# A change to a kernel

A Trainium2 kernel in Tile for eight cores. Each change is traced through the code before it is run; then its result is given, and at the end why.

## The inputs

From the reference program:

~~~python
kernel_name = 'mk_adj_resnorm_d1_adj_r2_dffa20'
_drawn_inputs = setup_float32
def setup_float32(seed: int=0):
    np.random.seed(seed)
    _w = jnp.asarray
    def _rec_inputs():
        import jax
        import jax.numpy as jnp
        _gk = jax.random.key(0)
        x = -0.0002928 + 1 * jax.random.normal(jax.random.fold_in(_gk, 1), (8192, 128), jnp.float32)
        _w = (1.0 + jnp.arange(8192, dtype=jnp.float32)) ** (-0.5)
        _w = _w / _w.mean()
        _pij = jnp.clip(0.000976562 * _w[:, None] * _w[None, :], 0.0, 1.0)
        _a = jax.random.uniform(jax.random.fold_in(_gk, 2), (8192, 8192)) < _pij
        _a = jnp.logical_or(_a, jnp.eye(8192, dtype=bool))
        _af = _a.astype(jnp.float32)
        _af = _af * jax.random.uniform(jax.random.fold_in(_gk, 3), (8192, 8192), jnp.float32, 0.05, 6.10351e-05)
        adj = _af
        return (x, adj)
    x, adj = _rec_inputs()
    def _L0_gnn_setup():
        import jax, jax.numpy as jnp
        import numpy as np
        N_NODES = 8192
        D_FEAT = 128
        key = jax.random.key(0)
        k1, k2, k3, k4 = jax.random.split(key, 4)
        X = jax.random.normal(k1, (N_NODES, D_FEAT), dtype=jnp.float32)
        A_hat = jax.random.uniform(k2, (N_NODES, N_NODES), dtype=jnp.float32) / N_NODES
        w = jax.random.uniform(k3, (N_NODES,), dtype=jnp.float32)
        W_agg = jax.random.normal(k4, (D_FEAT, D_FEAT), dtype=jnp.float32) / np.sqrt(D_FEAT)
        return {'X': X, 'A_hat': A_hat, 'w': w, 'W_agg': W_agg}
    _L0_gnn_all = _L0_gnn_setup()
    _L0_gnn_in = {k: v for k, v in _L0_gnn_all.items() if k in ('w', 'W_agg')}
    del _L0_gnn_all
    return {'x': x, 'adj': adj, 'L0_gnn_w': _L0_gnn_in['w'], 'L0_gnn_W_agg': _L0_gnn_in['W_agg']}
def setup_float32(seed=0):
    import zlib
    import numpy as np
    out = dict(_drawn_inputs(seed))
    spreads = {}
    factors = {}
    for name, (base, spread) in spreads.items():
        noise = np.random.default_rng([zlib.crc32(name.encode()), seed]).standard_normal(out[name].shape)
        drawn = base * np.exp(spread * noise) if base else spread * noise
        out[name] = jnp.asarray(drawn.astype(out[name].dtype))
    for name, factor in factors.items():
        out[name] = (out[name] * factor).astype(out[name].dtype)
    return out
def setup_inputs():
    return {k: jnp.asarray(v).astype(jnp.bfloat16) for k, v in setup_float32(0).items()}
~~~

## The kernel

This version passes the check below.

~~~python
import concourse.bass as bass
import concourse.tile as tile
from concourse import mybir
from concourse.libnrt import (
    PhysicalAddress,
    get_dma_mask_from_physical,
    logical_to_physical_core_id,
)
FP32 = mybir.dt.float32
BF16 = mybir.dt.bfloat16
ALU = mybir.AluOpType
ACTF = mybir.ActivationFunctionType
ENG = mybir.EngineType
N_CORES = 8
N = 8192
D = 128
HALF = N // 2
PAIR_ROWS = 2048
EPS = 1e-5
class Chunk:
    def __init__(self, name, off, n):
        self.name, self.off, self.n = name, off, n
        self.own, self.p = n // 2, n // 4
class Direct:
    def __init__(self, name, off, n):
        self.name, self.off, self.n, self.k = name, off, n, n // 32
SHARED = [Chunk("a0", 0, 512), Chunk("a1", 512, 512), Chunk("a2", 1024, 512), Chunk("b", 1536, 384)]
DIRECT = [Direct("d0", 1920, 96), Direct("d1", 2016, 32)]
D_OFF = DIRECT[0].off
D_ROWS = PAIR_ROWS - D_OFF
def input_shard_spec():
    return {"adj": (("core_a", "core_b"), "hbm")}
def route(arm, rank):
    lead = arm.logical - arm.logical % N_CORES
    target = logical_to_physical_core_id(lead + rank, arm.node_id_4, trn_type="TRN2")
    mask = get_dma_mask_from_physical(arm.pa.phys, target)
    return PhysicalAddress.from_phys(target), mask
def arrivals(arm, ranks):
    lead = arm.logical - arm.logical % N_CORES
    total = 0
    for r in ranks:
        src = logical_to_physical_core_id(lead + r, arm.node_id_4, trn_type="TRN2")
        total += get_dma_mask_from_physical(src, arm.pa.phys).bit_count()
    return total
def kernel(tc: tile.TileContext, ins: dict, outs: list) -> None:
    nc = tc.nc
    with (
        tc.sbuf_pool(name="const", bufs=1) as cpool,
        tc.sbuf_pool(name="araw", bufs=20) as apool,
        tc.sbuf_pool(name="work", bufs=3) as work,
        tc.sbuf_pool(name="tp", bufs=3) as tpool,
        tc.psum_pool(name="pagg", bufs=3) as pagg,
        tc.psum_pool(name="pout", bufs=2) as pout,
        tc.psum_pool(name="psig", bufs=1) as psig,
    ):
        part = {
            c.name: cpool.tile([128, c.own], BF16, name=f"part_{c.name}") for c in SHARED
        }
        recv = {
            c.name: cpool.tile([c.p, N_CORES, 2, D], BF16, name=f"recv_{c.name}") for c in SHARED
        }
        for d in DIRECT:
            recv[d.name] = cpool.tile([128, 2, 4, d.n], BF16, name=f"recv_{d.name}")
            nc.vector.memset(recv[d.name][:], 0.0)
        shared = [t[:] for t in part.values()] + [t[:] for t in recv.values()]
        with (
            tc.collective(
                replica_groups=[list(range(N_CORES))],
                shared_outs=shared,
                sems=2 * len(SHARED) + len(DIRECT),
            ) as cc,
            tc.manual_schedule(
                engines={ENG.DVE, ENG.PE, ENG.Activation, ENG.SP, ENG.Pool}
            ),
        ):
            Body(tc, cc, ins, outs[0], part, recv, cpool, apool, work, tpool, pagg, pout, psig).run()
class Body:
    def __init__(self, tc, cc, ins, out, part, recv, cpool, apool, work, tpool, pagg, pout, psig):
        self.tc, self.nc, self.cc = tc, tc.nc, cc
        self.ins, self.out, self.part, self.recv = ins, out, part, recv
        self.cpool, self.apool, self.work, self.tpool = cpool, apool, work, tpool
        self.pagg, self.pout, self.psig = pagg, pout, psig
        names = [c.name for c in SHARED]
        self.xsem = {n: cc.sems[i] for i, n in enumerate(names)}
        gathered = names + [d.name for d in DIRECT]
        self.gsem = {n: cc.sems[len(names) + i] for i, n in enumerate(gathered)}
        self.hooks = []
        self.y, self.mv, self.rs = {}, {}, {}
    def setup(self):
        nc, cpool = self.nc, self.cpool
        x, w, wagg = self.ins["x"], self.ins["L0_gnn_w"], self.ins["L0_gnn_W_agg"]
        pid = nc.partition_id()
        h = pid & 1
        pair = nc.s_assert_within(pid >> 1, 0, 3)
        self.h, self.is0 = h, pid == 0
        self.x_sb = [cpool.tile([128, 16, D], BF16, name=f"x_sb{m}") for m in range(2)]
        x_half = x[bass.ds(h * HALF, HALF), :].rearrange("(q m r u) f -> m q r (u f)", q=4, m=2, r=32)
        for m in range(2):
            nc.scalar.dma_start(self.x_sb[m][:], x_half[m])
        x2row = x[:, :].rearrange("(q k) f -> q (k f)", k=2)
        w2row = w[:].rearrange("(q k) -> q k", k=2)
        base = pair * (PAIR_ROWS // 2) + h
        na = SHARED[0].p * 3
        w_row = cpool.tile([1, D_ROWS], BF16, name="w_row")
        nc.gpsimd.dma_start(
            w_row[:], w[bass.ds(pair * PAIR_ROWS + D_OFF, D_ROWS)].unsqueeze(0)
        )
        b = SHARED[3]
        wo_a = cpool.tile([128, 3, 2], BF16, name="wo_a")
        wo_b = cpool.tile([b.p, 1, 2], BF16, name="wo_b")
        wo_d = {d.name: cpool.tile([128, d.k], BF16, name=f"wo_{d.name}") for d in DIRECT}
        xo_a = cpool.tile([128, 3, 2 * D], BF16, name="xo_a")
        xo_b = cpool.tile([b.p, 1, 2 * D], BF16, name="xo_b")
        xo_d = {d.name: cpool.tile([128, d.k, D], BF16, name=f"xo_{d.name}") for d in DIRECT}
        w_sb = self.w_sb = cpool.tile([D, D], BF16, name="w_sb")
        with nc.allow_non_contiguous_dma(reason="per-row scalars"):
            nc.gpsimd.dma_start(
                wo_a[:], w2row[bass.ds(base, na, step=2)].rearrange("(s p) k -> p s k", s=3)
            )
            nc.gpsimd.dma_start(wo_b[:, 0], w2row[bass.ds(base + b.off // 2, b.p, step=2)])
            for d in DIRECT:
                nc.gpsimd.dma_start(
                    wo_d[d.name][:],
                    bass.AP(tensor=w, offset=d.off, ap=[[PAIR_ROWS, 4], [d.k, 32], [1, d.k]]),
                )
        nc.gpsimd.dma_start(w_sb[:], wagg[:, :])
        nc.gpsimd.dma_start(
            xo_a[:], x2row[bass.ds(base, na, step=2)].rearrange("(s p) c -> p s c", s=3)
        )
        nc.gpsimd.dma_start(xo_b[:, 0], x2row[bass.ds(base + b.off // 2, b.p, step=2)])
        for d in DIRECT:
            nc.gpsimd.dma_start(
                xo_d[d.name][:],
                bass.AP(
                    tensor=x, offset=d.off * D, ap=[[PAIR_ROWS * D, 4], [d.k * D, 32], [1, d.k * D]]
                ),
            )
        eps_sb = self.eps_sb = cpool.tile([128, 1], FP32, name="eps_sb")
        nc.gpsimd.memset(eps_sb[:], EPS)
        ones = cpool.tile([1, 128], BF16, name="ones")
        nc.gpsimd.memset(ones[:], 1.0)
        sg_a = cpool.tile([128, 3, 2], FP32, name="sg_a")
        sg_b = cpool.tile([b.p, 1, 2], FP32, name="sg_b")
        nc.scalar.activation(sg_a[:], wo_a[:], ACTF.Sigmoid)
        nc.scalar.activation(sg_b[:], wo_b[:], ACTF.Sigmoid)
        sn_a = cpool.tile([128, 3, 2], FP32, name="sn_a")
        sn_b = cpool.tile([b.p, 1, 2], FP32, name="sn_b")
        nc.scalar.activation(sn_a[:], wo_a[:], ACTF.Sigmoid, scale=-1.0)
        nc.scalar.activation(sn_b[:], wo_b[:], ACTF.Sigmoid, scale=-1.0)
        sn_d = {d.name: cpool.tile([128, d.k], FP32, name=f"sn_{d.name}") for d in DIRECT}
        for d in DIRECT:
            nc.scalar.activation(sn_d[d.name][:], wo_d[d.name][:], ACTF.Sigmoid, scale=-1.0)
        pw = self.psig.tile([128, D_ROWS], FP32, name="pw")
        nc.tensor.matmul(pw[:], lhsT=ones[:], rhs=w_row[:], start=True, stop=True)
        self.s_bc = cpool.tile([128, D_ROWS], FP32, name="s_bc")
        nc.scalar.activation(self.s_bc[:], pw[:], ACTF.Sigmoid)
        warm = cpool.tile([128, 1], FP32, name="warm")
        nc.scalar.activation(warm[:], eps_sb[:], ACTF.Sqrt)
        self.sg, self.x2 = {}, {}
        for i, c in enumerate(SHARED):
            if c is b:
                xo, sn, self.sg[c.name] = xo_b[:, 0], sn_b[:, 0], sg_b[:, 0]
            else:
                xo, sn, self.sg[c.name] = xo_a[:, i], sn_a[:, i], sg_a[:, i]
            self.keep(c.name, c.p, 2, xo.rearrange("p (k f) -> p k f", k=2), sn)
        for d in DIRECT:
            self.keep(d.name, 128, d.k, xo_d[d.name][:], sn_d[d.name][:])
        self.yo = {c.name: self.cpool.tile([c.p, 2, D], BF16, name=f"yo_{c.name}") for c in SHARED}
        for d in DIRECT:
            self.yo[d.name] = self.cpool.tile([128, d.k, D], BF16, name=f"yo_{d.name}")
    def keep(self, name, p, k, xo, sn):
        nc = self.nc
        nc.gpsimd.tensor_scalar(sn, sn, 1.0, None, ALU.add)
        x2 = self.cpool.tile([p, k, D], FP32, name=f"x2_{name}")
        for j in range(k):
            nc.gpsimd.tensor_scalar(x2[:, j], xo[:, j], sn[:, j : j + 1], None, ALU.mult)
        self.x2[name] = x2
    def swap(self, c, agp):
        for arm in self.tc.SwitchCoreId([ENG.Pool], n=512):
            rank = arm.logical % N_CORES
            pa, mask = route(arm, rank ^ 1)
            self.cc.remote_dma(
                self.part[c.name][:], agp[:, 1 - rank % 2],
                remote_sem=self.xsem[c.name],
                pid=pa.pnc, routing_id=pa.rid, dma_engine_mask=mask,
            )
            self.cc.wait_inc(
                self.xsem[c.name], arrivals(arm, [rank ^ 1]), acquire=[self.part[c.name][:]]
            )
    def gather(self, name, src, slot):
        dst = self.recv[name]
        for arm in self.tc.SwitchCoreId([ENG.Pool], n=512):
            rank = arm.logical % N_CORES
            pa, mask = route(arm, 0)
            self.cc.remote_dma(
                slot(dst, rank), src,
                remote_sem=self.gsem[name],
                pid=pa.pnc, routing_id=pa.rid, dma_engine_mask=mask,
            )
            if rank == 0:
                self.cc.wait_inc(
                    self.gsem[name], arrivals(arm, range(N_CORES)), acquire=[dst[:]]
                )
    def load(self, src, cols):
        raw = self.apool.tile([128, cols], BF16, name="raw", tag=f"raw{cols}",
                              bufs=20 if cols == 1024 else 2)
        self.nc.sync.dma_start(raw[:], src)
        return raw
    def transpose(self, dst, raw, ms):
        pairs = raw[:].bitcast(FP32).rearrange("p (m r b) -> p m b r", m=ms, r=32)
        flat = dst.rearrange("p t c e -> p (t c e)").bitcast(FP32)
        self.nc.vector.transpose(flat.rearrange("p (m b c) -> p m b c", m=ms, b=8), pairs)
    def unit(self, off, n, pieces=1):
        nc, g = self.nc, n // 32
        adj = self.ins["adj"]
        nt, cols = 32 // pieces, 1024 // pieces
        ps = self.pagg.tile([128, 128], FP32, name="ps")
        for m in range(pieces):
            t_sb = self.tpool.tile([128, g, nt // 2, 32, 2], BF16, name="t_sb",
                                   tag=f"t{g}_{pieces}", bufs=3 if g == 4 else pieces)
            for i in range(g):
                src = adj[off + 32 * i : off + 32 * i + 32, :].rearrange("c (q m) -> q c m", q=4)
                raw = self.load(src[:, :, m * cols : (m + 1) * cols], cols)
                self.transpose(t_sb[:, i], raw, 2 // pieces)
                self.groups += 1.0 / pieces
                self.run_hooks()
            for tt in range(nt):
                t = m * nt + tt
                nc.tensor.matmul(
                    ps[:, :n], lhsT=self.x_sb[t // 16][:, t % 16],
                    rhs=t_sb[:, :, tt // 2, :, tt % 2],
                    start=(t == 0), stop=(t == 31),
                )
        return ps
    def run_hooks(self):
        while self.hooks and self.hooks[0][0] <= self.groups:
            self.hooks.pop(0)[1]()
    def at(self, lag, fn):
        self.hooks.append((self.groups + lag, fn))
        self.hooks.sort(key=lambda e: e[0])
    def project(self, c, agp):
        nc, p = self.nc, c.p
        po = self.pout.tile([128, 2, D], FP32, name="po")
        for k in range(2):
            mine = agp[:, bass.ds(self.h, 1), :].rearrange("f o (p k) -> f (o k) p", k=2)[:, k]
            nc.tensor.matmul(po[:p, k], lhsT=mine, rhs=self.w_sb[:], start=True, stop=False)
            other = self.part[c.name][:].rearrange("f (p k) -> f k p", k=2)[:, k]
            nc.tensor.matmul(po[:p, k], lhsT=other, rhs=self.w_sb[:], start=False, stop=True)
        z = self.work.tile([128, 2, D], FP32, name="z")
        for k in range(2):
            nc.scalar.activation(
                z[:p, k], po[:p, k], ACTF.Relu, scale=self.sg[c.name][:, k : k + 1]
            )
        self.y[c.name] = z
    def stats(self, name, p, k):
        nc = self.nc
        y = self.y[name]
        st = self.work.tile([128, 3, 6], FP32, name="st")
        mv = self.work.tile([128, 3, 2], FP32, name="mv")
        rs = self.work.tile([128, 3], FP32, name="rs")
        for j in range(k):
            nc.vector.bn_stats(st[:p, j], y[:p, j])
        for j in range(k):
            nc.vector.bn_aggr(mv[:p, j], st[:p, j])
        nc.scalar.activation(rs[:p, :k], mv[:p, :k, 1], ACTF.Sqrt, bias=self.eps_sb[:p])
        self.mv[name], self.rs[name] = mv, rs
    def shared_stats(self, c):
        z = self.y[c.name]
        self.nc.vector.tensor_tensor(z[: c.p], z[: c.p], self.x2[c.name][:], ALU.add)
        self.stats(c.name, c.p, 2)
    def normalise(self, name, p, k):
        nc = self.nc
        mv, rs, y = self.mv[name], self.rs[name], self.y[name]
        nb = self.work.tile([128, 3], FP32, name="nb")
        nc.vector.reciprocal(rs[:p, :k], rs[:p, :k])
        nc.vector.scalar_tensor_tensor(
            nb[:p, :k], mv[:p, :k, 0], -1.0, rs[:p, :k], ALU.mult, ALU.mult
        )
        for j in range(k):
            nc.scalar.activation(
                self.yo[name][:, j], y[:p, j], ACTF.Identity,
                bias=nb[:p, j : j + 1], scale=rs[:p, j : j + 1],
            )
    def shared_finish(self, c):
        self.normalise(c.name, c.p, 2)
        self.gather(c.name, self.yo[c.name][:], lambda dst, r: dst[:, r])
    def shared_chunk(self, c, lags):
        agp = self.work.tile([128, 2, c.own], BF16, name="agp", tag=f"agp{c.n}", bufs=2)
        for s in range(c.n // 128):
            ps = self.unit(c.off + 128 * s, 128)
            self.nc.scalar.copy(
                agp[:, :, 64 * s : 64 * s + 64].rearrange("f h (p k) -> f p h k", k=2),
                ps[:].rearrange("f (p h k) -> f p h k", h=2, k=2),
            )
        self.swap(c, agp)
        self.last_agp = agp
        for lag, fn in zip(
            lags,
            (lambda: self.project(c, agp), lambda: self.shared_stats(c), lambda: self.shared_finish(c)),
        ):
            self.at(lag, fn)
    def direct_evac(self, d, ps):
        ag = self.work.tile([128, d.n], BF16, name=f"ag_{d.name}", bufs=1)
        o = d.off - D_OFF
        self.nc.vector.tensor_tensor(
            ag[:], ps[:, : d.n], self.s_bc[:, o : o + d.n], ALU.mult
        )
        self.gather(d.name, ag[:], lambda dst, r: dst[:, r % 2, r // 2])
    def direct_project(self, d):
        nc = self.nc
        po = self.pout.tile([128, d.k, D], FP32, name=f"po_{d.name}", bufs=1)
        for b in range(d.k):
            for hh in range(2):
                lhsT = self.recv[d.name][:, hh].rearrange("f q (i k) -> f k (q i)", k=d.k)[:, b]
                nc.tensor.matmul(
                    po[:, b], lhsT=lhsT, rhs=self.w_sb[:],
                    start=(hh == 0), stop=(hh == 1),
                )
        self.po_d = getattr(self, "po_d", {})
        self.po_d[d.name] = po
    def direct_stats(self, d):
        y = self.work.tile([128, d.k, D], FP32, name=f"y_{d.name}", bufs=1)
        self.nc.vector.scalar_tensor_tensor(
            y[:], self.po_d[d.name][:], 0.0, self.x2[d.name][:], ALU.max, ALU.add
        )
        self.y[d.name] = y
        self.stats(d.name, 128, d.k)
    def direct_last(self, d):
        nc = self.nc
        mv, rs, y = self.mv[d.name], self.rs[d.name], self.y[d.name]
        nc.vector.reciprocal(rs[:, : d.k], rs[:, : d.k])
        for j in range(d.k):
            nc.vector.tensor_scalar(
                self.yo[d.name][:, j], y[:, j], mv[:, j, 0:1], rs[:, j : j + 1],
                ALU.subtract, ALU.mult,
            )
    def store_shared(self, c):
        dst = bass.AP(
            tensor=self.out, offset=c.off * D,
            ap=[[4 * D, c.p], [PAIR_ROWS * D, 4], [1, 4 * D]],
        )
        src = self.recv[c.name][:].rearrange("p (q h) k f -> p q (h k f)", h=2)
        self.nc.sync.dma_start(dst, src, cond=self.is0)
    def store_direct(self, d):
        dst = bass.AP(
            tensor=self.out, offset=d.off * D,
            ap=[[PAIR_ROWS * D, 4], [d.k * D, 32], [1, d.k * D]],
        )
        self.nc.sync.dma_start(
            dst, self.yo[d.name][:].rearrange("p k f -> p (k f)"), cond=self.is0
        )
    def run(self):
        self.groups = 0.0
        self.setup()
        a0, a1, a2, b = SHARED
        d0, d1 = DIRECT
        for c in (a0, a1):
            self.shared_chunk(c, (8, 10, 11))
        self.shared_chunk(a2, (8, 10, 11))
        self.shared_chunk(b, (99, 99, 99))
        self.hooks = []
        agp_b = self.last_agp
        ps0 = self.unit(d0.off, d0.n)
        ps1 = self.unit(d1.off, d1.n, 2)
        self.direct_evac(d0, ps0)
        self.direct_evac(d1, ps1)
        self.project(b, agp_b)
        self.shared_stats(b)
        self.direct_project(d0)
        self.direct_project(d1)
        self.shared_finish(b)
        self.direct_stats(d0)
        self.normalise(d0.name, 128, d0.k)
        self.direct_stats(d1)
        self.direct_last(d1)
        for c in SHARED:
            self.store_shared(c)
        self.store_direct(d0)
        self.store_direct(d1)
~~~

## The check

Each version is built for the chip and then run in the instruction-level simulator with its race detector on. The run must end, and the outputs must be finite and agree with the reference within bounds. A version can fail by a data race, a semaphore race, a deadlock, NaN or inf, wrong values, a read of memory that it has not written, or a refusal by the build. The simulator fills memory that was never written with NaN and refuses most reads of bytes that still belong to an earlier tile. Tile gives a tile its slot at its first write; tiles of one tag take their slots in the order in which the code first writes them, while other ready work may be reordered; a deadlock over slots is found when the kernel is built. The race detector takes semaphore waits and drains, with what follows from them, as order. Queue order serves between TensorE's matmuls and transposes, except in the row-tile case below; on another engine it does not order a compute instruction's write after an earlier compute instruction's read, whatever the distance. It also counts as data races, when nothing orders them, two engines on one PSUM bank and 32-partition quadrant, reads included; two matmuls from different row tiles of one tiling mode into one bank and quadrant; and two Pool instructions in which different Q7 cores both read or both write the same 16 partitions, the cores being counted from each operand's start partition. A wait on an engine's compute instruction covers its earlier compute instructions. Most reads of SBUF or PSUM bytes last written under another tensor's name are refused, padding included.

## Change 1, to the kernel above

~~~diff
--- before.py
+++ after.py
@@ -203,24 +203,28 @@
                 )
     def load(self, src, cols):
         raw = self.apool.tile([128, cols], BF16, name="raw", tag=f"raw{cols}",
-                              bufs=20 if cols == 1024 else 2)
+                              bufs=7 if cols == 1024 else 2)
         self.nc.sync.dma_start(raw[:], src)
         return raw
+    def group_src(self, row):
+        return self.ins["adj"][row : row + 32, :].rearrange("c (q m) -> q c m", q=4)
     def transpose(self, dst, raw, ms):
         pairs = raw[:].bitcast(FP32).rearrange("p (m r b) -> p m b r", m=ms, r=32)
         flat = dst.rearrange("p t c e -> p (t c e)").bitcast(FP32)
         self.nc.vector.transpose(flat.rearrange("p (m b c) -> p m b c", m=ms, b=8), pairs)
     def unit(self, off, n, pieces=1):
         nc, g = self.nc, n // 32
-        adj = self.ins["adj"]
         nt, cols = 32 // pieces, 1024 // pieces
         ps = self.pagg.tile([128, 128], FP32, name="ps")
         for m in range(pieces):
             t_sb = self.tpool.tile([128, g, nt // 2, 32, 2], BF16, name="t_sb",
                                    tag=f"t{g}_{pieces}", bufs=3 if g == 4 else pieces)
             for i in range(g):
-                src = adj[off + 32 * i : off + 32 * i + 32, :].rearrange("c (q m) -> q c m", q=4)
-                raw = self.load(src[:, :, m * cols : (m + 1) * cols], cols)
+                if self.early:
+                    raw = self.early.pop(0)
+                else:
+                    src = self.group_src(off + 32 * i)
+                    raw = self.load(src[:, :, m * cols : (m + 1) * cols], cols)
                 self.transpose(t_sb[:, i], raw, 2 // pieces)
                 self.groups += 1.0 / pieces
                 self.run_hooks()
@@ -334,13 +338,13 @@
                 self.yo[d.name][:, j], y[:, j], mv[:, j, 0:1], rs[:, j : j + 1],
                 ALU.subtract, ALU.mult,
             )
-    def store_shared(self, c):
+    def store_shared(self, c, queue):
         dst = bass.AP(
             tensor=self.out, offset=c.off * D,
             ap=[[4 * D, c.p], [PAIR_ROWS * D, 4], [1, 4 * D]],
         )
         src = self.recv[c.name][:].rearrange("p (q h) k f -> p q (h k f)", h=2)
-        self.nc.sync.dma_start(dst, src, cond=self.is0)
+        queue.dma_start(dst, src, cond=self.is0)
     def store_direct(self, d):
         dst = bass.AP(
             tensor=self.out, offset=d.off * D,
@@ -351,12 +355,13 @@
         )
     def run(self):
         self.groups = 0.0
+        self.early = [self.load(self.group_src(32 * i), 1024) for i in range(4)]
         self.setup()
         a0, a1, a2, b = SHARED
         d0, d1 = DIRECT
         for c in (a0, a1):
-            self.shared_chunk(c, (8, 10, 11))
-        self.shared_chunk(a2, (8, 10, 11))
+            self.shared_chunk(c, (10, 12, 13))
+        self.shared_chunk(a2, (10, 12, 13))
         self.shared_chunk(b, (99, 99, 99))
         self.hooks = []
         agp_b = self.last_agp
@@ -373,7 +378,8 @@
         self.normalise(d0.name, 128, d0.k)
         self.direct_stats(d1)
         self.direct_last(d1)
-        for c in SHARED:
-            self.store_shared(c)
+        for c in (a0, a1, a2):
+            self.store_shared(c, self.nc.sync)
+        self.store_shared(b, self.nc.scalar)
         self.store_direct(d0)
         self.store_direct(d1)
~~~

### Trace

1. Hunks in order.
 - `load`: tag `raw1024` falls from 20 slots to 7; `raw512` stays at 2.
 - `group_src`: a new helper that returns 32 rows of `adj` as [4, 32, 2048].
 - `unit`: takes a tile from `self.early` while the list is not empty, otherwise loads as before.
 - `store_shared`: gains a `queue` argument.
 - `run`, top: four loads before `setup()`.
 - `run`, chunks: lags of a0, a1 and a2 go from (8, 10, 11) to (10, 12, 13).
 - `run`, end: stores of a0, a1, a2 stay on `nc.sync`; the store of b moves to `nc.scalar`.

2. Slots of `raw1024`. Can seven slots lock with four taken early? The four early loads are the first writes and take slots 0 to 3. Unit 0 of a0 has g = 4, so `self.early.pop(0)` runs at i = 0, 1, 2, 3 and the list is then empty. Unit 1 loads groups 4, 5, 6 into slots 4, 5, 6; group 7 needs slot 0, which group 0's transpose frees. That transpose depends only on its own load and on a `t_sb` slot. In the middle, group 30 takes slot 30 % 7 = 2 after group 23's transpose. Last, d0 has g = 3, groups 60, 61, 62; group 62 goes to slot 6 after group 55. On SP every load waits on an older DVE transpose, and no DVE transpose waits on a later load. No cycle arises here, and the space needed shrinks.

3. Do the early tiles hold the right rows? `self.group_src(32 * i)` gives rows 0, 32, 64, 96. Unit 0 of a0 has off = 0, n = 128 and pieces = 1, so `cols` = 1024 and the slice it would have loaded is the full last dimension. The source is [4, 32, 2048], partitions formed from q and c by the DMA exactly as the old expression formed them for `m` = 0.
 The width needs resolving: `(q m)` with q = 4 over 8192 columns gives m = 2048, while the tile has [128, 1024] and the old slice is `0:1024`. The early load passes the unsliced view. The number of columns of `adj` decides this: `input_shard_spec` returns `"adj": (("core_a", "core_b"), "hbm")`, and `x_half` takes `HALF` = 4096 rows of x by `h`. PAIR_ROWS = 2048 rows by 4096 columns is thus each core's shard, so m = 1024 and the unsliced view is [4, 32, 1024]. That corrects the 2048 above and in step 1; the early load matches the old one in shape and content.

4. Does issuing these loads before `setup` disturb anything? They are SP DMAs reading the input `adj`, which nothing writes, into fresh slots. `setup` uses the scalar and gpsimd queues for DMAs. `self.early` is assigned before the first `unit`, and `self.groups` still counts every group, popped or loaded, since `self.groups += 1.0 / pieces` lies outside the branch.

5. Hooks, by hand. `at` stores `(self.groups + lag, fn)`; `run_hooks` fires while `self.hooks[0][0] <= self.groups`, and is called only inside `unit`.
 - a0: four units of four groups, so `groups` is 16 when its hooks are registered. They are due at 26, 28, 29. Chunk a1 runs groups 17 to 32, so all three fire.
 - a1: registered at 32, due at 42, 44, 45. Chunk a2 runs groups 33 to 48, so all fire.
 - a2: registered at 48, due at 58, 60, 61. Chunk b has n = 384, `c.n // 128` = 3 units, 12 groups, so `groups` runs 49 to 60.
 At 58 `project(a2)` fires. At 60, the last group of b, `shared_stats(a2)` fires, as 60 <= 60. The next entry is 61, and 61 <= 60 is false. All counts are sums of 1.0, so no rounding enters.

6. Does the entry at 61 run later? After `self.shared_chunk(b, (99, 99, 99))`, which adds entries at 159, the next line is `self.hooks = []`. That removes the b entries, which `run` calls by hand below, and with them the a2 entry at 61. The lines after it call `self.shared_finish(b)` only; no line calls it for a2. Under the old lag 11 the entry was due at 59 and fired. So `normalise("a2", ...)` and `gather("a2", ...)` are never emitted.

7. What does the loss take with it? `gather` held the `remote_dma` into `recv_a2` from all eight ranks, the increments of `self.gsem["a2"]`, and rank 0's `wait_inc` with `acquire=[dst[:]]`. Sends and wait vanish together, so nothing hangs on that semaphore. `yo_a2` is neither written nor read. `rs` and `mv` of a2 are written by `stats` and not read.

8. Who else writes `recv_a2`? The `memset` of `recv` tiles is inside `for d in DIRECT:`, so it covers d0 and d1 only. `recv_a2` is [128, 8, 2, 128] BF16 in `const`, named in `shared_outs`, and has no writer left on any core.
 `for c in (a0, a1, a2): self.store_shared(c, self.nc.sync)` still reads it: `src = self.recv[c.name][:]...`, with `cond=self.is0`, so core 0 performs the DMA. All 128 partitions of 4 KiB each are never-written bytes, and they go to output rows 1024 to 1535 of each pair's 2048. This is a read of unwritten memory, certain on every schedule; if carried onward, it leaves NaN in the output.

9. Could the build stop first? `recv_a2` is listed in `shared_outs`, as are the other `recv` tiles, which on ranks 1 to 7 have no local write in the printed lines. How the builder treats such a tile with no remote writer at all is not in the printed lines, so no refusal is assumed.

10. Buffers under the longer lags. `agp512` has 2 slots: a0's is read by `project` at group 26, and a2's, which reuses the slot, is first written after its first unit, at group 36. a1's agp is read at 42 with no later claimant. `z`, `mv`, `rs` have 3 slots and the chunks use them in order, a2 at 58 to 60, then b after the direct units. `po` has 2 slots; each is drained by its Relu in the same hook. These close.

11. The store of b on `nc.scalar`. The Trainium skill's DMA page says DMAs from SP and ACT share the same 16 engines, with order coming only from the completion semaphore. This store reads `recv_b`, acquired by rank 0's `wait_inc` in `gather`, and writes rows offset 1536 to 1919 of each pair, disjoint from a0 to a2 (0 to 1535) and from d0, d1 (1920 on). No order between the stores is needed. On ACT it comes after `normalise(d0)`, and nothing on ACT follows that the gather of b could depend on.

12. Weighing. Seven slots, early loads, and the ACT store close. The certain fault is a2's finish, due at 61 with only 60 groups before the list is cleared, so `store_shared(a2)` reads `recv_a2`, which nothing writes. The forecast is a failure as a read of never-written memory; NaN reported at the output is the nearest alternative form of the same fault.

Verdict before the run: it reads memory that it has not written, or goes out of bounds (chance of passing: 3 in 100).

### Result

The version read memory that it had not written, or went out of bounds.

~~~text
concourse.bass_interp.WorkerFailure: Worker process crashed during simulation: 1 (exit code 1)
Worker 1 raised RuntimeError: Attempt to read data for sbuf tensor recv_a2_121 (id: 12) accessed memory that's uninitialized
~~~

## Trying a fix

Steps 5, 6 and 8 found it: the refused tensor `recv_a2_121` is the tile whose only filler was the finish due at group 61, dropped after 60. The repair must bring that third a2 lag to 12 or less; a0 and a1 finish in time.

~~~diff
--- before.py
+++ after.py
@@ -362,5 +362,5 @@
         for c in (a0, a1):
             self.shared_chunk(c, (10, 12, 13))
-        self.shared_chunk(a2, (10, 12, 13))
+        self.shared_chunk(a2, (10, 11, 12))
         self.shared_chunk(b, (99, 99, 99))
         self.hooks = []
~~~

The a2 hooks fall due at 58, 59 and 60, and chunk b ends on group 60, so `gather` of a2 is emitted before the list is cleared. The longer lags of a0 and a1, the seven slots and the early loads stay. The remaining risk is a second fault hidden by the first, most of all in the conditional store of b on ACT; slots and semaphores otherwise count as in the passing kernel, so a pass is likely. Chance of passing: 91 in 100.

The patched version passed the check.

The pass confirms that a2's finish runs before `self.hooks = []`. The patched version was not run on a chip. The patch cures the fault. It gives up one group of the added lag on a2's stats and finish. The cause's "must bring that third a2 lag to 12 or less" is false: a hand call of `shared_finish(a2)` before the stores could serve too. No run tested the seven slots, early loads or ACT store alone.

## Why change 1 failed

The deciding rule is in the code: `run_hooks` is called only inside `unit`, so an entry runs only if its due count is reached before `self.hooks = []` empties the list. In the first kernel the last a2 lag was 11, so the entry was due at 59 and fired before that line. A chip would be harmed too: the failing program holds no transfer into `recv_a2`, so the store would put whatever SBUF holds into output rows (not run).

The trace in hindsight. The forecast was right, and by the real cause. Steps 5 and 6 decided it, and step 8 followed it to the unwritten read. Steps 1 and 3 first gave "[4, 32, 2048]"; with 4096 columns per shard the shape is [4, 32, 1024], which step 3 itself corrected. Three side statements are false, and none touches the verdict. Step 2 has every load wait on an older transpose, but the first seven of `raw1024` and the two of `raw512` take free slots. Step 7 says `mv` of a2 is not read, but `stats` itself reads `mv[:p, :k, 1]` in its Sqrt; only `rs` goes unread. Step 9 says the other `recv` tiles have no local write on ranks 1 to 7, but the memset that step 8 cites writes those of d0 and d1 on every rank. The result settles the doubt of step 9: the build accepted `recv_a2` without a writer. Step 8 has "core 0 performs the DMA", from `cond=self.is0`; the message says "Worker 1", and which core that is does not appear in the print. The patched version keeps the seven slots, early loads and ACT store, which steps 2, 3, 4 and 11 had found harmless, and it passed.

To carry over. When the lags of deferred hooks are raised, recompute each due count against the last count reached before the list is cleared, and find what each discarded hook alone would have written.
